# A change to a kernel

A Trainium2 kernel in raw Bass. Each change is traced through the code before it is run; then its result is given, and at the end why.

## The inputs

The reference program's inputs, by name, type and shape:

~~~text
x: float32 [6250, 64]
src: int32 [100000]
dst: int32 [100000]
edge_attr_32: float32 [100000, 32]
edge_type_2: int32 [100000]
L0_gnn_relation_emb: float32 [2, 64]
L0_gnn_att_w: float32 [128, 1]
L0_gnn_att_b: float32 [1]
L0_gnn_W_w: float32 [64, 64]
L0_gnn_W_b: float32 [64]
L1_gnn_ew1: float32 [160, 64]
L1_gnn_eb1: float32 [64]
L1_gnn_ew2: float32 [64, 64]
L1_gnn_eb2: float32 [64]
L1_gnn_nw1: float32 [128, 64]
L1_gnn_nb1: float32 [64]
L1_gnn_nw2: float32 [64, 64]
L1_gnn_nb2: float32 [64]
~~~

## The kernel

This version passes the check below. Parts that the changes do not touch are left out, as marked.

~~~python
import concourse.bass as bass
from concourse import mybir
from contextlib import ExitStack
# ... lines 4 to 9 stand in the diff
N = 6250
E = 100000
D = 64
A = 32
P = 128
HI = -(-N // P)
TG = 16
# ... lines 17 to 20 left out
WIN = 2 * P
NB = HI + 1
B2 = 3 * NB // 4
ST = 832
SG = ST // TG
SS = ST + TG
FULL = E // P
R = D + A + 4
KEY, DST, TYP0, TYP1 = range(D + A, R)
TT = 7
C7 = 7
# ... lines 32 to 37 stand in the diff
EPS = 1e-05
assert (EG - 1) * GE + TAIL * TG == E and HI == C7 * NC and TT * P >= ST
assert (E + (P - 1) * HI + HI) // P <= ST and EG % 2 == 1 and SG % 2 == 0
assert HI * P == 8 * EJ and FULL * P <= E and ST - FULL >= 0
def bass_gnn_two_layers(nc, x, src, dst, attr, etype, rel, att_w, att_b, WT, W_b,
                        ew1, eb1, ew2, eb2, nw1, nb1, nw2, nb2, out):
    sorted_rec = nc.dram_tensor("sorted_rec", (P * SS, R), f32, kind="Internal").ap()
    q_table = nc.dram_tensor("q_table", (HI * P, D), f32, kind="Internal").ap()
# ... lines 46 to 49 left out
    with ctx:
        def sb(name, shape, dt=f32):
            return ctx.enter_context(nc.sbuf_tensor(name, shape, dt))
        def sem(name):
            return ctx.enter_context(nc.semaphore(name))
        def sems(name, n):
            return [sem(f"{name}{k}") for k in range(n)]
        def merged(ap):
            return ap.rearrange("p a b -> p (a b)")
# ... lines 59 to 62 left out
        sort_buf = sb("sort_buf", [P, HI * 3 * D // 2])
# ... lines 64 to 69 left out
        attr_in = [sb(f"attr_in{s}", [P, TG, A]) for s in range(2)]
        rec = [sb(f"rec{s}", [P, TG, R]) for s in range(2)]
# ... lines 72 to 77 left out
        win_i = sb("win_i", [P, EG], i32)
        far = sb("far", [P, 1])
        outside = sb("outside", [P, 1])
        slow_i = sb("slow_i", [P, 1], i32)
        count = sb("count", [P, NB])
# ... lines 83 to 89 stand in the diff
        ones = sb("ones", [P, P])
        start = sb("start", [P, NB])
        in_group = [sb(f"in_group{s}", [P, NB], bf16) for s in range(2)]
        total = sb("total", [P, NB])
        tiles_i = sb("tiles_i", [P, NB], i32)
        tiles_j = sb("tiles_j", [P, NB], i32)
# ... lines 96 to 98 left out
        reset = of_sort(NB * (TG + 1)).rearrange("p (b k) -> p b k", b=NB)
        marks = of_sort(NB * (TG + 1)).rearrange("p (b k) -> p b k", b=NB)
        ranks = of_sort(NB * (TG + 1)).rearrange("p (b k) -> p b k", b=NB)
        picked = of_sort(NB * (TG)).rearrange("p (b k) -> p b k", b=NB)
        off = picked[:, 0:EG, :]
        base = sb("base", [P, NB])
# ... lines 105 to 110 left out
        t_cmp = merged(ranks)[:, 0:2 * TT * (HI - 1)].rearrange("p (t b) -> p t b", b=HI - 1)
        t_hi = sb("t_hi", [P, 2, TT])
        t_slot = sb("t_slot", [P, TT])
        t_out = sb("t_out", [P, 2, TT], i32)
        tile_hi = sb("tile_hi", [1, TT * P], i32)
        tile_slot = sb("tile_slot", [1, TT * P], i32)
        gidx = [sb(f"gidx{s}", [P, TG], i32) for s in range(2)]
# ... lines 118 to 123 stand in the diff
        both = [sb(f"both{s}", [P, TG, 2 * D]) for s in range(2)]
        zeros = sb("zeros", [P, 512], bf16)
        zero_rec = sb("zero_rec", [P, 1, R])
        acc0 = sb("acc0", [P, HI + SLOTS, 2 * D])
        junk_dve, junk_act, hi_h = (merged(acc0[:, 8 * n:8 * n + 4, :]).bitcast(bf16)[:, 0:EJ] for n in range(3))
        xs = sb("xs", [P, HI, D])
        att = sb("att", [P, 2, HI])
        xw = sb("xw", [P, HI])
# ... lines 132 to 147 left out
        ptab = sb("ptab", [P, HI, D])
        acc1 = sb("acc1", [P, HI + 3 * L1B, W])
        aggr = [sb(f"aggr{s}", [P, C7, W]) for s in range(2)]
        part = [hot_all[:, 0, r * C7 * D:(r + 1) * C7 * D].rearrange("p (h d) -> p h d", d=D) for r in range(2)]
        th = [merged(both[s][:, 0:4, :])[:, 0:C7 * D].rearrange("p (h d) -> p h d", d=D) for s in range(2)]
        tmp = merged(both[0][:, 4:8, :])[:, 0:C7 * D].rearrange("p (h d) -> p h d", d=D)
        mean = sb("mean", [P, C7])
# ... lines 155 to 160 stand in the diff
        attrT = [acc0[:, 8 * s:8 * s + 4, :] for s in range(2)]
        hrow = [merged(acc0[:, 16 + 10 * s:16 + 10 * s + 9, :])[:, 0:TG * W].rearrange("p (t w) -> p t w", w=W) for s in range(2)]
        hotT = acc0[:, 36:52, :]
        q_out = merged(acc0[:, 0:25, :])[:, 0:HI * D].rearrange("p (h d) -> p h d", d=D)
        hidT, nT = ([hot_all[0:W, n, 8 * P * s:8 * P * s + C7 * P] for s in range(2)] for n in range(2))
        psum = ctx.enter_context(nc.psum_tensor("psum", [P, 8, 512], f32))
        banks = psum[:, :, :].rearrange("p b n -> p (b n)")
# ... lines 168 to 173 stand in the diff
        memset_done = sem("memset_done")
        tail_zeroed = sem("tail_zeroed")
        zeroed = sem("zeroed")
# ... lines 177 to 196 left out
        att_ready = sem("att_ready")
        srec0_in = sems("srec0_in", 2)
        hot0_ready = sem("hot0_ready")
# ... lines 200 to 205 stand in the diff
        n_T1c = sem("n_T1c")
        n_lin = sem("n_lin")
        n_th = sem("n_th")
# ... lines 209 to 215 left out
        n_q = sem("n_q")
        q_stored = sem("q_stored")
        srec1_in = sems("srec1_in", 2)
        idx1_ready = sem("idx1_ready")
        rows1_in = sems("rows1_in", 2)
        hot1_ready = sem("hot1_ready")
        attr_packed = sem("attr_packed")
        attrT_done = sem("attrT_done")
        attrT_copied = sem("attrT_copied")
        hotT_done = sem("hotT_done")
        hotT_copied = sem("hotT_copied")
        pre_done = sem("pre_done")
        pre_added = sem("pre_added")
# ... lines 229 to 231 left out
        ones_set = sem("ones_set")
# ... lines 233 to 246 left out
        at = {}
        block = ctx.enter_context(nc.Block())
        def zero_last_tiles(eng, start, stop, done):
            eng.wait_ge(prep, at["ends"])
            eng.wait_ge(tail_zeroed, 16)
            ends = [eng.alloc_register(f"end{k}") for k in range(C7)]
            with eng.Fori(start, stop) as i:
                eng.load(ends, ends_i[0:1, bass.ts(i, C7)])
                for k in range(C7):
                    end = eng.snap(ends[k], min_val=0, max_val=ST - 1)
                    eng.dma_start(by_tile[:, bass.ds(end, 1), :], zero_rec[:, :, :]).then_inc(done, 16)
        @block.vector
        def _(dve):
            def chain(semaphore, start=0):
                n = [0]
                def step(ins):
                    n[0] += 1
                    ins.then_inc(semaphore, 1)
                    dve.wait_ge(semaphore, start + n[0])
                return step, n
# ... lines 267 to 318 left out
            def rank(g, s, n_slot):
# ... lines 320 to 337 left out
                if n_slot is not None:
                    dve.wait_ge(scattered[s], 16 * TG * n_slot)
                dve.scalar_tensor_tensor(place[s][:, :], pos_j[:, :], float(SS), pos_k[:, :], ALU.mult, ALU.add).then_inc(place_ready, 1)
# ... lines 341 to 348 left out
            def split_window(g, s, n_slot):
# ... lines 350 to 354 left out
                dve.wait_ge(xwin_in[s], 16 * (1 if n_slot is None else n_slot + 1))
                hi, mid, lo = (xpart[s][:, k, :, :] for k in range(3))
# ... lines 357 to 361 left out
            def indices(g, s, n_slot):
                if n_slot is not None:
                    dve.wait_ge(x_gathered[s], 16 * TG * n_slot)
                dve.tensor_copy(gidx[s][:, :], meta[:, bass.ts(g, TG), 1]).then_inc(xidx_ready, 1)
            def places(fast):
                def group(g, s, n_slot):
# ... lines 368 to 379 left out
            slow = dve.value_load(slow_i[0:1, 0:1], min_val=0, max_val=P)
# ... lines 381 to 386 left out
            dve.wait_ge(memset_done, MEMSETS)
# ... lines 388 to 405 left out
            dve.memset(acc0[:, :, :], 0.0).then_inc(added0, 1)
# ... lines 407 to 413 left out
            def edges0(g, s, n_slot, first):
                dve.wait_ge(srec0_in[s], 16 * n_slot)
                if not first:
                    dve.wait_ge(sums0, g - 1)
                hot_matrix(s, rec[s][:, :, KEY]).then_inc(hot0_ready, 1)
            def add0(g, s):
# ... lines 420 to 423 left out
                dve.tensor_tensor(view, banks[:, 2048 * s:2048 * s + SLOTS * 2 * D], view, ALU.add).then_inc(added0, 1)
# ... lines 425 to 427 left out
            with dve.Fori(1, SG // 2) as i:
                for s in range(2):
                    edges0(2 * i + s, s, i + 1, False)
# ... lines 431 to 436 stand in the diff
                nstep(dve.tensor_tensor(target, rows, mean[:, :].unsqueeze(2).to_broadcast([P, C7, D]), ALU.subtract))
                nstep(dve.tensor_tensor(tmp[:, :, :], target, target, ALU.mult))
                nstep(dve.tensor_reduce(var[b][:, :], tmp[:, :, :], AX.X, ALU.add))
                nstep(dve.tensor_scalar(var[b][:, :], var[b][:, :], 1.0 / D, EPS, ALU.mult, ALU.add))
            def scale(target, b):
                return dve.tensor_tensor(target, target, rstd[b][:, :].unsqueeze(2).to_broadcast([P, C7, D]), ALU.mult)
            step, n = chain(n_step)
            chunks = [slice(c * C7, (c + 1) * C7) for c in range(NC)]
            for c in range(NC + 2):
                if c < NC:
                    rows = th[c % 2][:, :, :]
                    dve.wait_ge(n_th, c + 1)
                    step(dve.tensor_tensor(rows, rows, xs[:, chunks[c], :], ALU.add))
                    centre(step, rows, x1[:, chunks[c], 0:D], c % 2)
                    at["var", c] = n[0]
                if 1 <= c <= NC:
                    dve.wait_ge(n_rstd, c)
                    scale(x1[:, chunks[c - 1], 0:D], (c - 1) % 2).then_inc(n_x1, 1)
# ... lines 455 to 470 stand in the diff
                        dve.wait_ge(h_ready, 4 * g + q - 7)
                    dve.tensor_tensor(pre[s][:, 4 * q:4 * q + 4, :],
                                      psum[:, 6 + q % 2, 0:4 * D].rearrange("p (t d) -> p t d", d=D),
                                      qrow[s][:, 4 * q:4 * q + 4, :], ALU.add).then_inc(pre_added, 1)
            def add1(g):
                h0 = dve.value_load(tile_hi[0:1, bass.ds(g * TG, 1)], min_val=0, max_val=HI - 1)
                dve.wait_ge(sums1, g + 1)
# ... lines 478 to 497 stand in the diff
                    dve.wait_ge(f_out, c - 1)
                dve.tensor_tensor(hidT[c % 2][0:D, :].rearrange("p (b n) -> p b n", b=2), psum[0:D, 4:6, 0:CW // 2],
                                  x1T[0:D, c * CW:(c + 1) * CW].rearrange("p (b n) -> p b n", b=2), ALU.add).then_inc(f_sum, 1)
            step, n = chain(f_step)
            dve.wait_ge(sums1, SG)
            add_nodes(0)
            for c in range(NC + 1):
                if c + 1 < NC:
                    add_nodes(c + 1)
                if c < NC:
                    rows = th[0][:, :, :]
# ... lines 509 to 513 left out
                if c >= 1:
                    dve.wait_ge(f_rstd, c)
                    scale(xs[:, chunks[c - 1], :], (c - 1) % 2).then_inc(f_ready, 1)
        @block.sync
        def _(sp):
            sp.wait_ge(memset_done, 3)
            for a, t, done in ((src, src_i, src_loaded), (dst, dst_i, loaded), (etype, typ_i, loaded)):
                full = a[0:(EG - 1) * GE].rearrange("(g p k) -> p g k", p=P, k=TG)
                sp.dma_start(t[:, 0:EG - 1, :], full).then_inc(done, 16)
                sp.dma_start(t[0:TAIL, EG - 1, :], a[(EG - 1) * GE:E].rearrange("(p k) -> p k", k=TG)).then_inc(done, 16)
# ... lines 524 to 526 left out
            sp.dma_start(xs[:, 0:HI - 1, :], x[0:last, :].rearrange("(h p) d -> p h d", p=P)).then_inc(node_in, 16)
            sp.dma_start(xs[0:N - last, HI - 1, :], x[last:N, :]).then_inc(node_in, 16)
            sp.dma_start(attw_b[:, :, :], att_w.rearrange("(h d) o -> o h d", h=2).to_broadcast([P, 2, D])).then_inc(node_in, 16)
            sp.dma_start(attb_b[:, :], att_b.unsqueeze(0).to_broadcast([P, 1])).then_inc(node_in, 16)
            sp.dma_start(rel_b[:, :, :], rel.unsqueeze(0).to_broadcast([P, 2, D])).then_inc(node_in, 16)
# ... lines 532 to 537 left out
            for q in range(4):
                sp.dma_start(ec_blk[A * q:A * (q + 1), q, :], ew1[2 * D:2 * D + A, :]).then_inc(node_in, 16)
            attr_v = attr.rearrange("e a -> (e a)")
            def load_attr(g, s):
                sp.dma_start(merged(attr_in[s][:, :, :]),
                             attr_v[bass.ts(g, GE * A)].rearrange("(p n) -> p n", p=P)).then_inc(attr_loaded[s], 16)
            def load_window(g, s):
                first = sp.value_load(win_i[0:1, bass.ds(g, 1)], min_val=0, max_val=N - WIN)
                sp.dma_start(xwin[s][:, :, :], x[bass.ds(first, WIN), :].rearrange("(w p) d -> p w d", p=P)).then_inc(xwin_in[s], 16)
            for s in range(2):
                load_attr(s, s)
            sp.wait_ge(prep, at["windows"])
# ... lines 550 to 552 left out
            def loads(fast):
# ... lines 554 to 561 left out
                sp.dma_start(merged(attr_in[0][0:TAIL, :, :]),
                             attr_v[(EG - 1) * GE * A:E * A].rearrange("(p n) -> p n", p=TAIL)).then_inc(attr_loaded[0], 16)
# ... lines 564 to 566 left out
            sp.wait_ge(prep, at["slow"])
            slow = sp.value_load(slow_i[0:1, 0:1], min_val=0, max_val=P)
# ... lines 569 to 572 left out
            sp.wait_ge(prep, at["table"])
# ... lines 574 to 580 left out
            def load_sorted0(g, s):
                sp.dma_start(merged(rec[s][:, :, :]), by_lane[:, bass.ts(g, TG * R)]).then_inc(srec0_in[s], 16)
            def load_sorted1(g, s):
                sp.dma_start(srec1[s], by_tile[:, bass.ts(g, TG), D:R]).then_inc(srec1_in[s], 16)
            for s in range(2):
                load_sorted0(s, s)
            with sp.Fori(1, SG // 2) as i:
# ... lines 588 to 597 stand in the diff
                sp.dma_start(q_table.rearrange("(h p) d -> p h d", p=P)[:, c * C7:(c + 1) * C7, :],
                             q_out[:, c * C7:(c + 1) * C7, :]).then_inc(q_stored, 16)
            with sp.Fori(1, SG // 2) as i:
                for s in range(2):
                    sp.wait_ge(hot1_ready, 2 * i + s - 1)
                    sp.wait_ge(attr_packed, 2 * i + s - 1)
                    load_sorted1(2 * i + s, s)
            for c in range(NC):
                sp.wait_ge(f_ready, c + 1)
                rows = min(C7 * P, N - c * C7 * P)
                full = rows // P
                o = out[c * C7 * P:c * C7 * P + full * P, :].rearrange("(h p) d -> p h d", p=P)
                sp.dma_start(o, xs[:, c * C7:c * C7 + full, :]).then_inc(stored, 16)
                if rows % P:
                    sp.dma_start(out[N - rows % P:N, :], xs[0:rows % P, HI - 1, :]).then_inc(stored, 16)
            sp.wait_ge(stored, 16 * (NC + 1))
        @block.gpsimd
        def _(pool):
            pool.memset(src_i[:, EG - 1, :], HI * P).then_inc(memset_done, 1)
            pool.memset(dst_i[:, EG - 1, :], N - 1).then_inc(memset_done, 1)
            pool.memset(typ_i[:, EG - 1, :], 0).then_inc(memset_done, 1)
            pool.memset(zero_rec[:, :, :], 0.0).then_inc(memset_done, 1)
            pool.iota(iota_b[:, :], [[1, NB]], base=0, channel_multiplier=0,
                      allow_small_or_imprecise_dtypes=True).then_inc(memset_done, 1)
# ... lines 622 to 628 stand in the diff
            pool.memset(zeros[:, :], 0.0).then_inc(memset_done, 1)
            pool.memset(ec_blk[:, :, :], 0.0).then_inc(memset_done, 1)
            pool.memset(power[:, :], -0.5).then_inc(memset_done, 1)
            pool.memset(Eab[:, :], 0.0).then_inc(memset_done, 1)
            pool.memset(xs[:, HI - 1, :], 0.0).then_inc(memset_done, 1)
            pool.wait_ge(memset_done, 15)
            pool.memset(reset[:, :, 0:1], 0.0).then_inc(memset_done, 1)
            pool.memset(first_row[0:1, :], 1.0).then_inc(memset_done, 1)
            pool.affine_select(out=lower[:, :], in_=ones[:, :], compare_op=ALU.is_gt, fill=0.0, base=0,
                               pattern=[[1, P]], channel_multiplier=-1).then_inc(memset_done, 1)
            pool.affine_select(out=not_lower[:, :], in_=ones[:, :], compare_op=ALU.is_ge, fill=0.0, base=0,
                               pattern=[[-1, P]], channel_multiplier=1).then_inc(memset_done, 1)
            pool.affine_select(out=ident[:, :], in_=ones[:, :], compare_op=ALU.is_equal, fill=0.0, base=0,
# ... lines 642 to 653 stand in the diff
            def scatter(s):
                for k in range(TG):
                    pool.indirect_dma_start(
                        out=sorted_rec, out_offset=bass.IndirectOffsetOnAxis(ap=place[s][:, k:k + 1], axis=0),
                        in_=rec[s][:, k, :], in_offset=None).then_inc(scattered[s], 16)
            def scatters(fast):
                pool.reg_mov(group, 0)
                pool.reg_mov(used, 0)
                pool.reg_mov(landed, 0)
                def one(s, first=False):
                    pool.reg_add(group, group, 1)
                    if not fast:
                        pool.wait_ge(zeroed, 16)
                        pool.wait_ge(xidx_ready, group)
                        if not first:
                            pool.wait_ge(scattered[s], used)
# ... lines 670 to 673 left out
                    pool.wait_ge(rec_ready, group)
                    pool.wait_ge(place_ready, group)
# ... lines 676 to 691 left out
            pool.wait_ge(zeroed, 16 * 5 * C7)
            pool.wait_ge(zeroed_pool, 16 * (HI - 5 * C7))
            pool.wait_ge(prep, at["slow"])
            slow = pool.value_load(slow_i[0:1, 0:1], min_val=0, max_val=P)
# ... lines 696 to 699 left out
            def types0(g, s, n_slot, first):
                pool.wait_ge(srec0_in[s], 16 * n_slot)
# ... lines 702 to 712 left out
            def roots(c, ready, count, used, done):
                pool.wait_ge(ready, count)
                if c >= 2:
                    pool.wait_ge(used, c - 1)
                pool.tensor_tensor(rstd[c % 2][:, :], var[c % 2][:, :], power[:, :], ALU.pow).then_inc(done, 1)
            pool.wait_ge(att_ready, 1)
            pool.wait_ge(added0, SG + 1)
            for c in range(NC + 3):
                if c < NC:
                    hs = slice(c * C7, (c + 1) * C7)
                    for r in range(2):
                        if c >= 1:
                            pool.wait_ge(n_agg, c)
                        pool.tensor_tensor(part[r][:, :, :], acc0[:, hs, r * D:(r + 1) * D],
                                           att[:, r, hs].unsqueeze(2).to_broadcast([P, C7, D]), ALU.mult).then_inc(agg_step, 1)
                    pool.wait_ge(agg_step, 2 * c + 2)
                    if c >= 2:
                        pool.wait_ge(n_T1, c - 1)
                    pool.tensor_tensor(aggr[c % 2][:, :, 0:D], part[0][:, :, :], part[1][:, :, :], ALU.add).then_inc(n_agg, 1)
                if c >= 3:
# ... lines 733 to 751 stand in the diff
        def _(act):
            act.wait_ge(memset_done, 4)
            act.wait_ge(src_loaded, 32)
            act.dma_start(by_tile[:, FULL:SS, :], zero_rec[:, :, :].to_broadcast([P, SS - FULL, R])).then_inc(tail_zeroed, 16)
            act.wait_ge(prep, at["hi"])
            for k, b in enumerate(range(B2, NB)):
# ... lines 758 to 762 left out
            def make_rec(g, s, n_slot, fast):
                act.wait_ge(attr_loaded[s], 16 * (1 if n_slot is None else n_slot + 1))
                if n_slot is not None:
                    act.wait_ge(scattered[s], 16 * TG * n_slot)
# ... lines 767 to 779 left out
            act.wait_ge(prep, max(at["slow"], at["meta"]))
            slow = act.value_load(slow_i[0:1, 0:1], min_val=0, max_val=P)
            with act.If(slow == 0):
                records(True)
            with act.Else():
                records(False)
            act.wait_ge(att_step, at["att"])
# ... lines 787 to 792 stand in the diff
                    if c >= 2:
                        act.wait_ge(n_lin, c - 1)
                    act.activation(nT[c % 2], pair(0)[0:W], ACT.Copy).then_inc(n_T1c, 1)
                if 0 <= c - 1 < NC:
                    k = c - 1
                    act.wait_ge(n_lin, k + 1)
                    if k >= 2:
                        act.wait_ge(n_step, at["var", k - 2])
                    act.activation(th[k % 2][:, :, :], psum[:, 6 + k % 2, 0:C7 * D].rearrange("p (h d) -> p h d", d=D), ACT.Tanh).then_inc(n_th, 1)
                if 0 <= c - 2 < NC:
                    k = c - 2
                    act.wait_ge(n_T2, k + 1)
                    act.activation(x1T[:, k * CW:(k + 1) * CW], pair(2)[0:W], ACT.Copy).then_inc(n_T2c, 1)
                if 0 <= c - 3 < NC:
                    k = c - 3
                    act.wait_ge(n_pq, k + 1)
                    act.activation(ptab[:, k * C7:(k + 1) * C7, :], pair(4).rearrange("p (h w) -> p h w", w=2 * D)[:, :, 0:D], ACT.Copy).then_inc(n_p, 1)
            act.wait_ge(w_step, 1)
            act.activation(ew2T[:, :], psum[0:D, 4, 0:W], ACT.Copy).then_inc(w_copied, 1)
            act.wait_ge(w_step, 2)
            act.activation(M65[:, :], psum[0:W, 5, 0:D], ACT.Copy).then_inc(w_copied, 1)
            for c in range(NC):
                act.wait_ge(x_lin, c + 1)
                act.activation(x1T[0:D, c * CW:(c + 1) * CW].rearrange("p (b n) -> p b n", b=2),
                               psum[0:D, 2 * (c % 2):2 * (c % 2) + 2, 0:CW // 2], ACT.Copy).then_inc(x_linc, 1)
            act.wait_ge(q_stored, 16 * NC)
            for s in range(2):
                act.activation(hrow[s][:, :, D:W], ones[:, 0:TG].unsqueeze(2), ACT.Copy).then_inc(ones_set, 1)
            def edge_group(g, s, n_slot, first):
                act.wait_ge(srec1_in[s], 16 * n_slot)
# ... lines 823 to 833 stand in the diff
                    act.activation(hotT[:, 4 * q:4 * q + 4, :], psum[:, 3 + q % 2, :].rearrange("p (t e) -> p t e", e=P), ACT.Copy).then_inc(hotT_copied, 1)
                for q in range(4):
                    act.wait_ge(pre_added, 4 * g + q + 1)
                    if not first and q == 0:
                        act.wait_ge(sums1, g - 1)
                    act.activation(hrow[s][:, 4 * q:4 * q + 4, 0:D], pre[s][:, 4 * q:4 * q + 4, :], ACT.Relu).then_inc(h_ready, 1)
# ... lines 840 to 844 left out
            act.wait_ge(sums1, SG)
            for s in range(2):
                act.activation(hidT[s][D:W, :], x1T[D:W, 0:CW], ACT.Copy).then_inc(ones_set, 1)
            for c in range(NC + 1):
                if c < NC:
# ... lines 850 to 852 left out
                    act.activation(nT[c % 2], pair(0)[0:W], ACT.Copy).then_inc(f_Tc, 1)
# ... lines 854 to 858 left out
        def _(pe):
            pe.wait_ge(memset_done, MEMSETS)
            pe.wait_ge(prep, at["count"])
            pe.matmul(psum[:, 0, 64:64 + NB], ones[:, :], count[:, :], start=True, stop=True).then_inc(sums_ready, 1)
            pe.wait_ge(prep, at["dst"])
            pe.matmul(psum[:, 1, 0:EG], first_row[:, :],
                      meta[:, :, 1].rearrange("p (g k) -> p g k", k=TG)[:, :, 0], start=True, stop=True).then_inc(sums_ready, 1)
            pe.wait_ge(prep, at["outside"])
            pe.matmul(psum[:, 2, 0:1], ones[:, :], outside[:, :], start=True, stop=True).then_inc(sums_ready, 1)
# ... lines 868 to 874 left out
            def prefix(g, s, first=False):
# ... lines 876 to 878 left out
                pe.matmul(psum[:, 2, 0:NB], lower[:, :], in_group[s][:, :], start=first, stop=True, skip_group_check=True).then_inc(prefix_done, 1)
# ... lines 880 to 890 left out
            def unsorted(fast):
                def group(g, s, n_slot, first=False, last=False):
# ... lines 893 to 905 left out
            pe.wait_ge(prep, at["slow"])
            slow = pe.value_load(slow_i[0:1, 0:1], min_val=0, max_val=P)
# ... lines 908 to 916 left out
            def sums_of_group0(g, s, first):
# ... lines 918 to 924 left out
                for k in range(TG):
                    ins = pe.matmul(banks[:, 2048 * s:2048 * s + 2048][:, bass.ts(slots[k], 2 * D)], hot[s][:, k, :], both[s][:, k, :],
                                    start=False, stop=True, skip_group_check=True)
# ... lines 928 to 930 left out
                sums_of_group0(s, s, True)
            with pe.Fori(1, SG // 2) as i:
                for s in range(2):
# ... lines 934 to 939 stand in the diff
                    if c >= 1:
                        pe.wait_ge(n_T1c, c)
                    for h in range(C7):
                        ins = pe.transpose(banks[0:W, h * P:(h + 1) * P], aggr[c % 2][:, h, :], ident[:, :])
                    ins.then_inc(n_T1, 1)
                if 0 <= c - 3 < NC:
                    k = c - 3
                    pe.wait_ge(n_T2c, k + 1)
                    if k >= 1:
                        pe.wait_ge(n_p, k)
                        pe.wait_ge(n_q, k)
# ... lines 951 to 969 left out
            pe.wait_ge(n_q, NC)
            pe.wait_ge(n_p, NC)
            pe.transpose(psum[0:D, 4, 0:W], ew2_65[:, :], ident[0:W, 0:W]).then_inc(w_step, 1)
            pe.wait_ge(w_copied, 1)
            pe.matmul(psum[0:W, 5, 0:D], ew2T[:, :], nb64[:, :], start=True, stop=True).then_inc(w_step, 1)
            for c in range(NC):
                if c >= 2:
                    pe.wait_ge(x_linc, c - 1)
                for b in range(2):
                    ins = pe.matmul(psum[0:D, 2 * (c % 2) + b, 0:CW // 2], na65[:, :],
                                    x1T[:, c * CW + b * CW // 2:c * CW + (b + 1) * CW // 2], start=True, stop=True)
                ins.then_inc(x_lin, 1)
# ... lines 982 to 999 stand in the diff
                        pe.wait_ge(hotT_copied, 4 * g + q - 1)
                    for k in range(4):
                        ins = pe.transpose(psum[:, 3 + q % 2, k * P:(k + 1) * P], hot[s][:, 4 * q + k, :], ident[:, :])
                    ins.then_inc(hotT_done, 1)
                def values(q):
                    if q == 0:
                        pe.wait_ge(attrT_copied, g + 1)
                    if not (first and s == 0 and q < 2):
                        pe.wait_ge(pre_added, 4 * g + q - 1)
                    bank = psum[:, 6 + q % 2, 0:4 * D]
                    pe.matmul(bank, attrT[s][:, q, :], merged(ec_blk[:, :, :]), start=True, stop=False, skip_group_check=True)
                    pe.wait_ge(hotT_copied, 4 * g + q + 1)
# ... lines 1012 to 1020 stand in the diff
                transpose_hot(3)
                values(2)
                values(3)
                if not (first and s == 0):
                    pe.wait_ge(added1, g + 1)
                for b in range(3):
                    pe.matmul(psum[:, b, :], zeros[:, 0:P], zeros[:, :], start=True, stop=False, skip_group_check=True)
                for k in range(TG):
                    if k % 4 == 0:
                        pe.wait_ge(h_ready, 4 * g + k // 4 + 1)
# ... lines 1031 to 1042 stand in the diff
            def transpose_sums(c):
                if c >= 1:
                    pe.wait_ge(f_Tc, c)
                for h in range(C7):
                    ins = pe.transpose(banks[0:W, h * P:(h + 1) * P], acc1[:, c * C7 + h, :], ident[:, :])
                ins.then_inc(f_T, 1)
            transpose_sums(0)
            for c in range(NC + 1):
                if c + 1 < NC:
                    transpose_sums(c + 1)
                if c < NC:
# ... lines 1054 to 1056 left out
                    for b in range(2):
                        ins = pe.matmul(psum[0:D, 4 + b, 0:H], M65[:, :], nT[c % 2][:, b * H:(b + 1) * H], start=True, stop=True)
                    ins.then_inc(f_hid, 1)
                if c >= 1:
                    k = c - 1
                    pe.wait_ge(f_hidc, k + 1)
                    if k >= 2:
                        pe.wait_ge(f_step, at["out", k - 2])
# ... lines 1065 to 1071 stand in the diff
def kernel(**inputs):
    import numpy as np
    import concourse.bacc as bacc
# ... lines 1075 to 1086 left out
~~~

## The check

Each version is built for the chip and then run in the instruction-level simulator with its race detector on. The run must end, and the outputs must be finite and agree with the reference within bounds. A version can fail by a data race, a semaphore race, a deadlock, NaN or inf, wrong values, a read of memory that it has not written, or a refusal by the build. The simulator fills memory that was never written with NaN and refuses most reads of bytes that still belong to an earlier tile.

## Change 1, to the kernel above

~~~diff
--- before.py
+++ after.py
@@ -4,6 +4,7 @@
 f32 = mybir.dt.float32
 i32 = mybir.dt.int32
 bf16 = mybir.dt.bfloat16
+f16 = mybir.dt.float16
 ALU = mybir.AluOpType
 ACT = mybir.ActivationFunctionType
 AX = mybir.AxisListType
@@ -32,6 +33,9 @@
 NC = HI // C7
 W = D + 1
 SLOTS = TG
+NQ = 3
+QT = SG * NQ
+QW = 6
 L1B = 7
 RANK_STEPS = 10
 SPLIT_STEPS = 4
@@ -83,7 +87,7 @@
         signs = sb("signs", [P, NB])
         half_b = sb("half_b", [P, NB])
         iota_b = sb("iota_b", [P, NB])
-        iota_w = sb("iota_w", [P, 2])
+        iota_w = sb("iota_w", [P, QW])
         lower = sb("lower", [P, P], bf16)
         not_lower = sb("not_lower", [P, P], bf16)
         first_row = sb("first_row", [P, P])
@@ -118,6 +122,7 @@
         iota_lo = sb("iota_lo", [P, P])
         ident = sb("ident", [P, P])
         ident_h = sb("ident_h", [P, P], bf16)
+        ident_16 = sb("ident_16", [P, P], f16)
         hot_all = sb("hot_all", [P, 2, TG * P])
         hot = [hot_all[:, s, :].rearrange("p (t e) -> p t e", e=P) for s in range(2)]
         win_hot = [hot_all[:, s, :].bitcast(bf16).rearrange("p (w e) -> p w e", w=2) for s in range(2)]
@@ -155,6 +160,16 @@
         var = [sb(f"var{s}", [P, C7]) for s in range(2)]
         power = sb("power", [P, C7])
         rstd = [sb(f"rstd{s}", [P, C7]) for s in range(2)]
+        q_dst, q_key, q_first, q_off, q_i, q_k = (picked.rearrange("p b k -> p (b k)")[:, 0:QT] if n == 0 else
+                                                  merged((reset, marks, ranks)[(n - 1) // 2])[:, ((n - 1) % 2) * QT:((n - 1) % 2 + 1) * QT]
+                                                  for n in range(6))
+        q_i, q_k = q_i.bitcast(i32), q_k.bitcast(i32)
+        q_block = sb("q_block", [P, QT], i32)
+        q_rel = sb("q_rel", [P, QT], f16)
+        slow_q = sb("slow_q", [P, 1], i32)
+        qpart = sort_buf[:, :].bitcast(bf16).rearrange("p (h c d) -> p h c d", c=3, d=D)
+        qrest = aggr[0][:, :, 0:D]
+        q_hot = merged(acc0[:, 52:61, :]).bitcast(bf16).rearrange("p (w e) -> p w e", w=QW)
         srec1 = [merged(rec[s][:, :, :])[:, 0:TG * (A + 4)].rearrange("p (t r) -> p t r", r=A + 4) for s in range(2)]
         qrow = [merged(both[s][:, 0:8, :]).rearrange("p (t d) -> p t d", d=D) for s in range(2)]
         pre = [merged(both[s][:, 8:16, :]).rearrange("p (t d) -> p t d", d=D) for s in range(2)]
@@ -168,6 +183,7 @@
         win_T = banks[:, 0:GE // 2].bitcast(bf16)
         CW = C7 * P
         pair = lambda b: banks[:, 512 * b:512 * b + CW]
+        relT = psum[:, 5, 0:NQ * P // 2].bitcast(f16)
         src_loaded = sem("src_loaded")
         loaded = sem("loaded")
         node_in = sem("node_in")
@@ -200,6 +216,12 @@
         both0_ready = sem("both0_ready")
         sums0 = sem("sums0")
         added0 = sem("added0")
+        q_seen = sem("q_seen")
+        q_sums = sem("q_sums")
+        q_step = sem("q_step")
+        part_step = sem("part_step")
+        relT_done = sem("relT_done")
+        q_hot_ready = sem("q_hot_ready")
         agg_step = sem("agg_step")
         n_agg = sem("n_agg")
         n_T1 = sem("n_T1")
@@ -431,6 +453,24 @@
                     add0(2 * i + s - 2, s)
             for s in range(2):
                 add0(SG - 2 + s, s)
+            step, n = chain(q_step)
+            dve.wait_ge(q_sums, 1)
+            step(dve.tensor_scalar(q_i, psum[:, 7, 0:QT], float((HI - QW) * P), None, ALU.min))
+            step(dve.tensor_scalar(q_block[:, :], q_i, 7, None, ALU.logical_shift_right))
+            step(dve.tensor_scalar(q_k, q_block[:, :], 7, None, ALU.logical_shift_left))
+            step(dve.tensor_copy(q_first, q_k))
+            step(dve.tensor_tensor(q_off, q_dst, q_first, ALU.subtract))
+            step(dve.tensor_copy(q_rel[:, :], q_off))
+            step(dve.tensor_scalar(q_off, q_off, -(QW * P - 1) / 2, None, ALU.add))
+            step(dve.tensor_tensor(q_off, q_off, q_off, ALU.mult))
+            step(dve.tensor_scalar(q_key, q_key, 1.0, None, ALU.min))
+            step(dve.tensor_tensor(q_off, q_off, q_key, ALU.mult))
+            step(dve.tensor_reduce(far[:, :], q_off, AX.X, ALU.max))
+            step(dve.tensor_scalar(outside[:, :], far[:, :], float((QW * P // 2) ** 2), None, ALU.is_ge))
+            at["q_outside"] = n[0]
+            dve.wait_ge(q_sums, 2)
+            step(dve.tensor_copy(slow_q[:, :], psum[:, 7, 0:1]))
+            at["q_slow"] = n[0]
             def centre(nstep, rows, target, b):
                 nstep(dve.tensor_reduce(mean[:, :], rows, AX.X, ALU.add))
                 nstep(dve.tensor_scalar(mean[:, :], mean[:, :], 1.0 / D, None, ALU.mult))
@@ -455,16 +495,35 @@
                 if c >= 2:
                     dve.wait_ge(n_p, c - 1)
                     dve.tensor_copy(q_out[:, chunks[c - 2], :], pair(4).rearrange("p (h w) -> p h w", w=2 * D)[:, :, D:2 * D]).then_inc(n_q, 1)
-            def edges1(g, s, n_slot, first):
+            def split_q():
+                step, n = chain(part_step)
+                for c, hs in enumerate(chunks):
+                    rows = q_out[:, hs, :]
+                    hi, mid, lo = (qpart[:, hs, k, :] for k in range(3))
+                    step(dve.tensor_copy(hi, rows))
+                    step(dve.tensor_tensor(qrest, rows, hi, ALU.subtract))
+                    step(dve.tensor_copy(mid, qrest))
+                    step(dve.tensor_tensor(lo, qrest, mid, ALU.subtract))
+                for s in range(2):
+                    step(dve.memset(qrow[s][:, TG - NQ:TG, :], 0.0))
+                at["parts"] = n[0]
+            def edges1(g, s, n_slot, first, tiles):
                 dve.wait_ge(srec1_in[s], 16 * n_slot)
                 if not first:
-                    dve.wait_ge(rows1_in[s], 16 * TG * (n_slot - 1))
+                    dve.wait_ge(rows1_in[s], 16 * tiles * (n_slot - 1))
                 dve.tensor_copy(gidx[s][:, :], srec1[s][:, :, DST - D]).then_inc(idx1_ready, 1)
                 if not first:
                     dve.wait_ge(sums1, g - 1)
                 hot_matrix(s, srec1[s][:, :, KEY - D]).then_inc(hot1_ready, 1)
-            def add_q(g, s, n_slot, first):
-                dve.wait_ge(rows1_in[s], 16 * TG * n_slot)
+            def window_matrices1(g, first=False):
+                dve.wait_ge(relT_done, g + 1)
+                if not first:
+                    dve.wait_ge(pre_done, 4 * g)
+                for w in range(QW):
+                    ins = dve.tensor_scalar(q_hot[:, w, :], relT, iota_w[:, w:w + 1], None, ALU.is_equal)
+                ins.then_inc(q_hot_ready, 1)
+            def add_q(g, s, n_slot, first, tiles):
+                dve.wait_ge(rows1_in[s], 16 * tiles * n_slot)
                 for q in range(4):
                     dve.wait_ge(pre_done, 4 * g + q + 1)
                     if not first:
@@ -478,20 +537,36 @@
                 dve.wait_ge(added1, g + 1)
                 view = merged(acc1[:, :, :])[:, bass.ds(h0 * W, 3 * L1B * W)].rearrange("p (b n) -> p b n", b=3)
                 dve.tensor_tensor(view, psum[:, 0:3, 0:L1B * W], view, ALU.add).then_inc(added1, 1)
-            for s in range(2):
-                edges1(s, s, 1, True)
-            for s in range(2):
-                add_q(s, s, 1, True)
-                add1(s)
-                edges1(2 + s, s, 2, False)
-            with dve.Fori(2, SG // 2) as i:
-                for s in range(2):
-                    add_q(2 * i + s - 2, s, i, False)
-                    add1(2 * i + s - 2)
-                    edges1(2 * i + s, s, i + 1, False)
-            for s in range(2):
-                add_q(SG - 2 + s, s, SG // 2, False)
-                add1(SG - 2 + s)
+            def layer1(mixed):
+                tiles = TG - NQ if mixed else TG
+                for s in range(2):
+                    edges1(s, s, 1, True, tiles)
+                if mixed:
+                    split_q()
+                    window_matrices1(0, True)
+                for s in range(2):
+                    add_q(s, s, 1, True, tiles)
+                    add1(s)
+                    if mixed:
+                        window_matrices1(s + 1)
+                    edges1(2 + s, s, 2, False, tiles)
+                with dve.Fori(2, SG // 2) as i:
+                    for s in range(2):
+                        add_q(2 * i + s - 2, s, i, False, tiles)
+                        add1(2 * i + s - 2)
+                        if mixed:
+                            window_matrices1(2 * i + s - 1)
+                        edges1(2 * i + s, s, i + 1, False, tiles)
+                for s in range(2):
+                    add_q(SG - 2 + s, s, SG // 2, False, tiles)
+                    add1(SG - 2 + s)
+                    if mixed and s == 0:
+                        window_matrices1(SG - 1)
+            slow = dve.value_load(slow_q[0:1, 0:1], min_val=0, max_val=P)
+            with dve.If(slow == 0):
+                layer1(True)
+            with dve.Else():
+                layer1(False)
             def add_nodes(c):
                 dve.wait_ge(f_hid, c + 1)
                 if c >= 2:
@@ -588,10 +663,12 @@
                 for s in range(2):
                     sp.wait_ge(both0_ready, 2 * i + s - 1)
                     sp.wait_ge(hot0_ready, 2 * i + s - 1)
+                    sp.wait_ge(q_seen, 2 * i + s - 1)
                     load_sorted0(2 * i + s, s)
             for s in range(2):
                 sp.wait_ge(both0_ready, SG - 1 + s)
                 sp.wait_ge(hot0_ready, SG - 1 + s)
+                sp.wait_ge(q_seen, SG - 1 + s)
                 load_sorted1(s, s)
             for c in range(NC):
                 sp.wait_ge(n_q, c + 1)
@@ -622,7 +699,7 @@
             pool.memset(ones[:, :], 1.0).then_inc(memset_done, 1)
             pool.iota(iota_lo[:, :], [[1, P]], base=1, channel_multiplier=0,
                       allow_small_or_imprecise_dtypes=True).then_inc(memset_done, 1)
-            pool.iota(iota_w[:, :], [[P, 2]], base=0, channel_multiplier=1,
+            pool.iota(iota_w[:, :], [[P, QW]], base=0, channel_multiplier=1,
                       allow_small_or_imprecise_dtypes=True).then_inc(memset_done, 1)
             pool.memset(reset[:, :, :], 1.0).then_inc(memset_done, 1)
             pool.memset(first_row[:, :], 0.0).then_inc(memset_done, 1)
@@ -642,12 +719,14 @@
                                pattern=[[1, P]], channel_multiplier=-1).then_inc(memset_done, 1)
             pool.affine_select(out=ident_h[:, :], in_=ones[:, :], compare_op=ALU.is_equal, fill=0.0, base=0,
                                pattern=[[1, P]], channel_multiplier=-1).then_inc(memset_done, 1)
+            pool.affine_select(out=ident_16[:, :], in_=ones[:, :], compare_op=ALU.is_equal, fill=0.0, base=0,
+                               pattern=[[1, P]], channel_multiplier=-1).then_inc(memset_done, 1)
             pool.iota(t_i[:, 0, :], [[1, TT]], base=0, channel_multiplier=TT).then_inc(memset_done, 1)
             group = pool.alloc_register("group")
             used = pool.alloc_register("used")
             landed = pool.alloc_register("landed")
-            def gather(table, rows, index, done):
-                for k in range(TG):
+            def gather(table, rows, index, done, tiles=TG):
+                for k in range(tiles):
                     pool.indirect_dma_start(
                         out=rows[:, k, 0:D], out_offset=None, in_=table,
                         in_offset=bass.IndirectOffsetOnAxis(ap=index[:, k:k + 1], axis=0)).then_inc(done, 16)
@@ -733,19 +812,25 @@
                     roots(c - 3, n_step, at["var", c - 3], n_x1, n_rstd)
             pool.wait_ge(q_stored, 16 * NC)
             pool.wait_ge(sums0, SG)
-            for s in range(2):
-                pool.wait_ge(idx1_ready, s + 1)
-                gather(q_table, qrow[s], gidx[s], rows1_in[s])
-            pool.reg_mov(group, 2)
-            pool.reg_mov(used, 0)
-            with pool.Fori(1, SG // 2) as i:
-                for s in range(2):
-                    pool.reg_add(group, group, 1)
-                    pool.reg_add(used, used, 4)
-                    pool.wait_ge(q_stored, 16 * NC)
-                    pool.wait_ge(idx1_ready, group)
-                    pool.wait_ge(pre_added, used)
-                    gather(q_table, qrow[s], gidx[s], rows1_in[s])
+            def rows_of_q(tiles):
+                for s in range(2):
+                    pool.wait_ge(idx1_ready, s + 1)
+                    gather(q_table, qrow[s], gidx[s], rows1_in[s], tiles)
+                pool.reg_mov(group, 2)
+                pool.reg_mov(used, 0)
+                with pool.Fori(1, SG // 2) as i:
+                    for s in range(2):
+                        pool.reg_add(group, group, 1)
+                        pool.reg_add(used, used, 4)
+                        pool.wait_ge(q_stored, 16 * NC)
+                        pool.wait_ge(idx1_ready, group)
+                        pool.wait_ge(pre_added, used)
+                        gather(q_table, qrow[s], gidx[s], rows1_in[s], tiles)
+            slow = pool.value_load(slow_q[0:1, 0:1], min_val=0, max_val=P)
+            with pool.If(slow == 0):
+                rows_of_q(TG - NQ)
+            with pool.Else():
+                rows_of_q(TG)
             for c in range(NC):
                 roots(c, f_step, at["var1", c], f_ready, f_rstd)
         @block.scalar
@@ -787,6 +872,15 @@
             for r in range(2):
                 ins = act.activation(att[:, r, :], xw[:, :], ACT.Sigmoid, bias=relw[:, r:r + 1])
             ins.then_inc(att_ready, 1)
+            def see(g, s, n_slot):
+                act.wait_ge(srec0_in[s], 16 * n_slot)
+                act.activation(q_dst[:, bass.ts(g, NQ)], rec[s][:, TG - NQ:TG, DST], ACT.Copy)
+                act.activation(q_key[:, bass.ts(g, NQ)], rec[s][:, TG - NQ:TG, KEY], ACT.Copy).then_inc(q_seen, 1)
+            for s in range(2):
+                see(s, s, 1)
+            with act.Fori(1, SG // 2) as i:
+                for s in range(2):
+                    see(2 * i + s, s, i + 1)
             for c in range(NC + 3):
                 if c < NC:
                     act.wait_ge(n_T1, c + 1)
@@ -823,11 +917,12 @@
                 if not first:
                     act.wait_ge(attrT_done, g - 1)
                 act.activation(attr_in[s][:, :, :], srec1[s][:, :, 0:A], ACT.Copy).then_inc(attr_packed, 1)
-                act.wait_ge(attrT_done, g + 1)
-                if not first:
-                    act.wait_ge(pre_done, 4 * (g - 1))
-                act.activation(attrT[s], psum[:, 5, :].rearrange("p (q e) -> p q e", e=P), ACT.Copy).then_inc(attrT_copied, 1)
                 for q in range(4):
+                    if q == 2:
+                        act.wait_ge(attrT_done, g + 1)
+                        if not first:
+                            act.wait_ge(pre_done, 4 * (g - 1))
+                        act.activation(attrT[s], psum[:, 5, :].rearrange("p (q e) -> p q e", e=P), ACT.Copy).then_inc(attrT_copied, 1)
                     act.wait_ge(hotT_done, 4 * g + q + 1)
                     if not (first and s == 0):
                         act.wait_ge(pre_done, 4 * g + q - 3)
@@ -934,6 +1029,11 @@
                     sums_of_group0(2 * i + s, s, False)
             pe.wait_ge(node_in, 16 * 21)
             pe.wait_ge(added0, SG + 1)
+            pe.wait_ge(q_seen, SG)
+            pe.matmul(psum[:, 7, 0:QT], first_row[:, :], q_dst, start=True, stop=True).then_inc(q_sums, 1)
+            pe.wait_ge(q_step, at["q_outside"])
+            pe.matmul(psum[:, 7, 0:1], ones[:, :], outside[:, :], start=True, stop=True).then_inc(q_sums, 1)
+            pe.wait_ge(q_step, at["q_slow"])
             for c in range(NC + 3):
                 if c < NC:
                     pe.wait_ge(n_agg, c + 1)
@@ -982,18 +1082,28 @@
             pe.wait_ge(x_linc, NC)
             pe.wait_ge(w_copied, 2)
             ptab_w = merged(ptab[:, :, :])
+            qpart_w = sort_buf[:, :].bitcast(bf16)
             def slot_at(v):
                 return v * W + (v // L1B) * (512 - L1B * W)
-            def edge_group(g, s, n_slot, first):
+            def edge_group(g, s, n_slot, first, mixed):
                 slots = load_tiles(slot_regs, tile_slot, g, SLOTS - 1)
                 his = load_tiles(hi_regs, tile_hi, g, HI - 1)
-                pe.wait_ge(attr_packed, g + 1)
                 if not (first and s == 0):
                     pe.wait_ge(attrT_copied, g)
-                packed = merged(attr_in[s][:, :, :])
-                for q in range(4):
-                    ins = pe.transpose(psum[:, 5, q * P:(q + 1) * P], packed[:, 4 * A * q:4 * A * (q + 1)], ident[:, :])
-                ins.then_inc(attrT_done, 1)
+                if mixed:
+                    pe.load(block_regs, q_block[0:1, bass.ts(g, NQ)])
+                    blocks = [pe.snap(r, min_val=0, max_val=HI - QW) for r in block_regs]
+                    for j in range(NQ):
+                        ins = pe.transpose(relT[:, j * P:(j + 1) * P], q_rel[:, bass.ds(g * NQ + j, 1)].to_broadcast([P, P]), ident_16[:, :])
+                    ins.then_inc(relT_done, 1)
+                def transpose_attributes():
+                    pe.wait_ge(attr_packed, g + 1)
+                    if mixed:
+                        pe.wait_ge(q_hot_ready, g + 1)
+                    packed = merged(attr_in[s][:, :, :])
+                    for q in range(4):
+                        ins = pe.transpose(psum[:, 5, q * P:(q + 1) * P], packed[:, 4 * A * q:4 * A * (q + 1)], ident[:, :])
+                    ins.then_inc(attrT_done, 1)
                 pe.wait_ge(hot1_ready, g + 1)
                 def transpose_hot(q):
                     if not (first and s == 0 and q < 2):
@@ -1012,9 +1122,18 @@
                     for k in range(4):
                         ins = pe.matmul(bank[:, k * D:(k + 1) * D], hotT[:, 4 * q + k, :],
                                         ptab_w[:, bass.ts(his[4 * q + k], D)], start=False, stop=True, skip_group_check=True)
+                    if mixed and q == 3:
+                        for j in range(NQ):
+                            k = 4 - NQ + j
+                            for n in range(3 * QW):
+                                w, part = n // 3, n % 3
+                                ins = pe.matmul(bank[:, k * D:(k + 1) * D], q_hot[:, w, j * P:(j + 1) * P],
+                                                qpart_w[:, (3 * w + part) * D:][:, bass.ds(blocks[j] * (3 * D), D)],
+                                                start=False, stop=True, skip_group_check=True)
                     ins.then_inc(pre_done, 1)
                 transpose_hot(0)
                 transpose_hot(1)
+                transpose_attributes()
                 values(0)
                 transpose_hot(2)
                 values(1)
@@ -1031,12 +1150,21 @@
                     ins = pe.matmul(banks[:, bass.ds(slot_at(slots[k]), W)], hot[s][:, k, :], hrow[s][:, k, :],
                                     start=False, stop=True, skip_group_check=True)
                 ins.then_inc(sums1, 1)
+            def layer1(mixed):
+                if mixed:
+                    pe.wait_ge(part_step, at["parts"])
+                for s in range(2):
+                    edge_group(s, s, 1, True, mixed)
+                with pe.Fori(1, SG // 2) as i:
+                    for s in range(2):
+                        edge_group(2 * i + s, s, i + 1, False, mixed)
             pe.wait_ge(ones_set, 2)
-            for s in range(2):
-                edge_group(s, s, 1, True)
-            with pe.Fori(1, SG // 2) as i:
-                for s in range(2):
-                    edge_group(2 * i + s, s, i + 1, False)
+            block_regs = [pe.alloc_register(f"block{j}") for j in range(NQ)]
+            slow = pe.value_load(slow_q[0:1, 0:1], min_val=0, max_val=P)
+            with pe.If(slow == 0):
+                layer1(True)
+            with pe.Else():
+                layer1(False)
             pe.wait_ge(ones_set, 4)
             pe.wait_ge(added1, SG + 1)
             H = CW // 2
@@ -1065,7 +1193,7 @@
                     for h in range(C7):
                         ins = pe.matmul(psum[:, 6 + k % 2, h * D:(h + 1) * D], hidT[k % 2][:, h * P:(h + 1) * P], nw2_65[:, :], start=True, stop=True)
                     ins.then_inc(f_out, 1)
-MEMSETS = 22
+MEMSETS = 23
 _INS = ["x", "src", "dst", "edge_attr_32", "edge_type_2", "L0_gnn_relation_emb", "L0_gnn_att_w", "L0_gnn_att_b",
         "L0_gnn_W_wT", "L0_gnn_W_b", "L1_gnn_ew1", "L1_gnn_eb1", "L1_gnn_ew2", "L1_gnn_eb2", "L1_gnn_nw1",
         "L1_gnn_nb1", "L1_gnn_nw2", "L1_gnn_nb2"]
~~~

### Trace

1. The diff, hunk by hunk.
 - Adds `f16`, `NQ = 3`, `QT = SG * NQ` and `QW = 6`. Widens `iota_w` to 6 columns and adds `ident_16`.
 - Adds views: `q_dst` to `q_k` on `picked`, `reset`, `marks`, `ranks`; `qpart` on `sort_buf`; `qrest` on `aggr[0]`; `q_hot` on `acc0[:, 52:61]`. Adds buffers `q_block`, `q_rel`, `slow_q`.
 - Adds `relT`, an f16 view of PSUM bank 5, and semaphores `q_seen` to `q_hot_ready`.
 - Vector: a `q_step` chain; `split_q` and `window_matrices1`; `layer1(mixed)` under an If on `slow_q`.
 - Sync: `q_seen` waits before `rec` is reloaded. Pool: `gather` takes a tile count, `rows_of_q`, one more memset count.
 - Scalar: `see`; the `attrT` copy moves to q == 2. Tensor: two bank 7 matmuls, `relT` transposes, window matmuls, an If. `MEMSETS` becomes 23.

2. Sizes. SG = 832/16 = 52, so QT = 156. HI = 49, NB = 50 and NC = 7. A half of a 50*17 = 850 element view holds 156, and two of them end at 312. `picked` has 800 elements. `q_hot` has 9*128 = 1152 fp32 = 2304 bf16 = 6*384, and NQ*P = 384. `acc0` has 65 rows, so rows 52 to 60 are inside. `qpart` needs 49*3*64 bf16 = 9408, and `sort_buf` has 49*96 = 4704 fp32 = 9408 bf16. All fit. SBUF growth is about 1.2 KB per partition, which is small.

3. Is MEMSETS right? One added `affine_select` increments `memset_done`, and 22 becomes 23. It stands after `pool.wait_ge(memset_done, 15)`, whose count is unchanged. This closes.

4. `see` and its readers. Groups 0 and 1, then i = 1 to 25, give 52 increments of `q_seen`, so all 156 columns are written. The first of its two activations carries no increment, but the Trainium skill describes ScalarE's queue as strict FIFO, and the increment is on the later one. Sync waits for `2*i + s - 1` before reloading slot s: for i = 1, s = 0 that is 1, meaning group 0 has been seen. The tail waits 51 and 52 before `load_sorted1`. This closes.

5. Bank 7. The first new matmul writes `psum[:, 7, 0:QT]` after `pe.wait_ge(added0, SG + 1)`, so the layer 0 sums have left. The second waits `at["q_outside"]`, after the vector engine's read of bank 7 in the `q_i` step. The main loop starts after `at["q_slow"]`, after the last read. This closes.

6. Who orders the readers of `slow_q`? Vector waits for its own step. Tensor waits for `at["q_slow"]`. Pool waits `q_stored` 16*NC; those DMAs follow `n_q`, which Vector increments after the `q_slow` step wait. All three are ordered.

7. Does the new handshake in bank 5 cycle? For g = 0, Tensor transposes `q_rel` into `relT` and increments `relT_done` to 1; Vector's `window_matrices1(0, True)` waits for 1 and raises `q_hot_ready` to 1; Tensor's `transpose_attributes` waits for 1 and overwrites bank 5. For g = 1, `relT` waits `attrT_copied` >= 1. `window_matrices1(1)` waits `relT_done` 2 and `pre_done` 4, so `q_hot` of g = 0 has been consumed. Vector reaches it after `add1(0)`, which needs `sums1` 1, and Tensor supplies that before group 1. In the middle, i = 2, s = 0: `add1(2)`, `window_matrices1(3)`, `edges1(4)`; Tensor's group 3 needs `hot1_ready` 4, given by the earlier `edges1(3)`. The last call is `window_matrices1(51)`, after `add1(50)`. No cycle appears.

8. The scalar order: hotT copies for q = 0 and 1 now precede the `attrT` copy. Tensor issues `transpose_hot(0)`, `transpose_hot(1)`, `transpose_attributes()`, then `values(0)`. For a later group, `transpose_hot(0)` waits for `hotT_copied` of the previous group's q = 2, already made. The orders agree.

9. Gather counts. With `mixed`, 13 gathers land 16*13 per group, and both `edges1` and `add_q` use `16 * tiles`. The unfilled tiles 13 to 15 of `qrow` are set to zero in `split_q`. This write is ordered before `add_q` by Vector's step waits, and pool writes only tiles 0 to 12. This closes.

10. Now `split_q`. It reads `rows = q_out[:, hs, :]`, for seven chunks. Are the writes visible? They were Vector's own copies, `.then_inc(n_q, 1)`. Chunk 0 was written several waited steps earlier, and chunk 6 is read only after 24 waited steps of `part_step`, each later on the same FIFO engine. Read after write closes.

11. Who overwrites `q_out` afterwards? It is `merged(acc0[:, 0:25, :])[:, 0:HI * D]`, fp32 elements 0 to 3135 of `acc0`. Before the change its only late reader was the store, so `q_stored` was the release. Now Vector reads it as well, after `edges1(0)` and `edges1(1)`. The writers on those rows are `attrT[0]` (elements 0 to 511), `attrT[1]` (1024 to 1535) and `hrow[0]`, `acc0[:, 16:25, :]`, elements 2048 to 2048 + 16*65 - 1 = 3087.

12. `attrT`: the scalar copy waits `attrT_done` g + 1, the transposes wait `q_hot_ready` g + 1, and Vector raises that after the last `split_q` step. Tensor also waits `part_step` at `at["parts"]`. So `attrT` is ordered. The relu into `hrow[0][:, :, 0:D]` waits `pre_added`, which follows `split_q` as well.

13. `hrow[0]`, column D: the scalar engine runs
 `act.wait_ge(q_stored, 16 * NC)`
 `act.activation(hrow[s][:, :, D:W], ones[:, 0:TG].unsqueeze(2), ACT.Copy).then_inc(ones_set, 1)`
 For s = 0 this writes elements 2048 + 65*t + 64, that is 2112, 2177, up to 3087. Chunk c of `q_out` is 448 elements wide: chunk 4 is 1792 to 2239, chunk 5 is 2240 to 2687, chunk 6 is 2688 to 3135. All 16 written columns fall in chunks 4 to 6.

14. Does anything order that write with `split_q`'s reads? Before it, the scalar engine waits for `x_lin`, `w_step` and `q_stored`. Tensor raises `x_lin` and `w_step` after `n_q` and `n_p`; its `part_step` wait comes later, in `layer1`, after `pe.wait_ge(ones_set, 2)`. `q_stored` follows from `n_q` through the DMA, and Vector raises `n_q` before `split_q`. So nothing makes the write wait for `split_q`.

15. In the other direction, does Vector wait for the write? `edges1(0)` and `edges1(1)` wait `srec1_in`; their `not first` waits do not apply. `split_q` waits only on `part_step`. No `ones_set` wait stands before it. `value_load(slow_q)` orders nothing with the scalar engine. The two accesses are unordered on every schedule. If the write lands first, 1.0 replaces q values of chunks 4 to 6 in `qpart`.

16. Is `split_q` executed? It is in the `slow == 0` branch. `slow_q` counts windows reaching beyond six blocks; on sorted edges it should be zero, since this is the fast path that the change aims at.

17. Remaining: `qrest` is `aggr[0]`, last read by the layer 0 transposes, which are finished before `n_p` NC. `qpart` on `sort_buf` is written after the q steps that used its views. No second fault was found in the printed lines.

18. Weighing: the unordered pair on `acc0`, the scalar engine's ones write into `hrow[0]` against the vector engine's reads of `q_out` in `split_q`, exists on every schedule of the fast path. The race detector should report it before the outputs are compared, where corrupted q rows could also show as wrong values. The forecast is a data race.

Verdict before the run: it fails with a data race (chance of passing: 5 in 100).

### Result

The version failed with a data race.

~~~text
RaceCondition: Single-core race (core 0)
WRITE(acc0) without proper synchronization with prior op READ(acc0) which is DVE instruction #1120, but this WRITE is only synchronized with DVE instructions through #1098.
Prior Instruction I-1040 : DVE TensorTensor wait:S[part_step]>=17 out=[dt.float32@aggr0_set:[[455, 128], [65, 7], [1, 64]]] in=[dt.float32@acc0_set+1792:[[8320, 128], [1, 448]], dt.bfloat16@sort_buf_set+5376:[[9408, 128], [192, 7], [1, 64]]] op=AluOpType.subtract  update:S[part_step]++1
Current Instruction I-3966 : ACT Activation wait:S[q_stored]>=112 out=[dt.float32@acc0_set+2112:[[8320, 128], [65, 16]]] in=[dt.float32@ones_set:[[128, 128], [1, 16]], 0, 1, 0] func=ActivationFunctionType.Copy  update:S[ones_set]++1
~~~

## Trying a fix

Steps 13 to 15 found this pair. I-3966 writes `acc0` from 2112, step 65, for `hrow[0]`. I-1040 reads 1792 to 2239, chunk 4 of `q_out`, in `split_q`. `q_stored` covers Vector only through #1098. Scalar needs `at["parts"]`, reachable on both branches.

~~~diff
--- before.py
+++ after.py
@@ -543,5 +543,4 @@
                     edges1(s, s, 1, True, tiles)
                 if mixed:
-                    split_q()
                     window_matrices1(0, True)
                 for s in range(2):
@@ -563,4 +562,5 @@
                     if mixed and s == 0:
                         window_matrices1(SG - 1)
+            split_q()
             slow = dve.value_load(slow_q[0:1, 0:1], min_val=0, max_val=P)
             with dve.If(slow == 0):
@@ -911,4 +911,5 @@
                                psum[0:D, 2 * (c % 2):2 * (c % 2) + 2, 0:CW // 2], ACT.Copy).then_inc(x_linc, 1)
             act.wait_ge(q_stored, 16 * NC)
+            act.wait_ge(part_step, at["parts"])
             for s in range(2):
                 act.activation(hrow[s][:, :, D:W], ones[:, 0:TG].unsqueeze(2), ACT.Copy).then_inc(ones_set, 1)
~~~

`split_q` now runs once before the If, so `part_step` reaches 30 on either branch, and the ones write follows every read of `q_out`. `split_q` waits for nothing but itself, so no cycle arises. Its zeros in `qrow` precede `idx1_ready` and thus the gathers, also when all 16 tiles are gathered. The sizes stay. The main risk is a second fault in the window matmuls, which the stopped run may not have reached. Chance of passing: 77 in 100.

The patched version passed the check.

The run confirms that the added wait orders the pair; the patched version was not run on a chip. It cures the fault. "Scalar needs `at["parts"]`" is loose: the last `q_out` read is step 26 of 30, so four more steps are waited for. The patch gives up running `edges1(0)` and `edges1(1)` ahead of the split, and the slow branch now splits rows it never uses. No run shown is known to take the slow branch.

## Why change 1 failed

Another engine may overwrite a buffer's bytes only when the write is ordered, directly or through other engines, after every earlier reader of those bytes. The rule follows from the Trainium skill's architecture page: engines run in parallel and synchronize only through semaphores. In the passing kernel the `q_table` store was the last printed reader of `q_out`, so `q_stored` sufficed. A chip would be exposed too: 1.0 could replace q values before they are split (not run).

The trace in hindsight. The forecast was right, for the real cause. Steps 11 to 15 decided it, and the patched version, which adds the missing wait, passed.

Step 16 is false in "counts windows reaching beyond six blocks": `far` is a maximum along each partition and `outside` is [P, 1], so the sum counts partitions, 0 to P. Its "it should be zero" was a guess; the report shows that the simulated program reached the mixed branch.

Step 17 rested on left-out lines (`of_sort`) for where `reset`, `marks`, `ranks` and `picked` lie; nothing printed shows it false.

To carry over. When a change adds a later reader of a buffer whose space another engine reuses, recheck every wait that released that space, including one-column initial writes such as the ones column, and see that each such write is ordered after the new reader on every branch where both run. A new wait is needed only where no existing chain of waits gives that order.
